# A change to a kernel

A Trainium2 kernel in raw Bass. Each change is traced through the code before it is run; then its result is given, and at the end why.

## The inputs

From the reference program:

~~~python
kernel_name = 'mk_gnn_ffn_d1_gnn_r8_ab3d14'
~~~

The reference program's inputs, by name, type and shape:

~~~text
x: float32 [12500, 256]
src: int32 [212500]
dst: int32 [212500]
L0_gnn_W: float32 [256, 256]
L0_gnn_att_src: float32 [4, 64]
L0_gnn_att_dst: float32 [4, 64]
L0_gnn_bias: float32 [256]
L0_gnn_ln_gamma: float32 [256]
L0_gnn_ln_beta: float32 [256]
L0_ffn_Wr: float32 [256, 8]
L0_ffn_br: float32 [8]
L0_ffn_W1: float32 [8, 256, 512]
L0_ffn_b1: float32 [8, 512]
L0_ffn_W2: float32 [8, 512, 256]
L0_ffn_b2: float32 [8, 256]
L0_ffn_gamma: float32 [256]
L0_ffn_beta: float32 [256]
~~~

## The kernel

This version passes the check below. Parts that the changes do not touch are left out, as marked.

~~~python
from contextlib import ExitStack
import math
import concourse.bass as bass
from concourse import mybir
F32 = mybir.dt.float32
BF16 = mybir.dt.bfloat16
I32 = mybir.dt.int32
U32 = mybir.dt.uint32
ALU = mybir.AluOpType
ACT = mybir.ActivationFunctionType
X = mybir.AxisListType.X
P = 128
TILES = 14
# ... lines 14 to 19 stand in the diff
BIG = 1e30
CAPACITY_FACTOR = 1.25
# ... lines 22 to 29 stand in the diff
    return chunks, steps, blocks, groups
class At:
    def __init__(self, k, mul, off):
        self.k, self.mul, self.off = k, mul, off
    def number(self, lead=0):
        return self.k * self.mul + (self.off + lead)
    def slot(self, lead=0):
        return (self.off + lead) % self.mul
    def landed(self, dmas, lead=0):
        return self.k * (16 * dmas) + 16 * dmas * ((self.off + lead) // self.mul + 1)
class Ticks:
    def __init__(self, sem, names, back):
        self.sem, self.names, self.back, self.at = sem, names.split(), back, 0
        assert len(set(self.names)) == len(self.names)
    def mark(self, name, ins):
        assert self.names[self.at % len(self.names)] == name, (name, self.names[self.at % len(self.names)])
        self.at += 1
        ins.then_inc(self.sem, 1)
    def value(self, name, at, lead=0):
        n = len(self.names)
        return at.k * (n * at.mul) + ((at.off + lead + self.back) * n + self.names.index(name) + 1)
    def wait(self, eng, name, at, lead=0):
        eng.wait_ge(self.sem, self.value(name, at, lead))
    def skip(self, eng, names, at):
        i = self.names.index(names[0])
        assert self.names[i:i + len(names)] == list(names) and self.at % len(self.names) == i
        eng.wait_ge(self.sem, self.value(names[0], at) - 1)
        eng.sem_inc(self.sem, len(names))
        self.at += len(names)
    def credit(self, eng, ahead=()):
        full = self.back - bool(ahead)
        self.at = self.names.index(ahead[0]) if ahead else 0
        eng.sem_inc(self.sem, len(self.names) * full + self.at)
    def rest(self, eng, ahead, then=None):
        n, a = self.names.index(then[0]) if then else len(self.names), self.at
        assert self.names[a - len(ahead):a] == list(ahead)
        if a < n:
            eng.wait_ge(self.sem, len(self.names) * (self.back - 1) + a)
            eng.sem_inc(self.sem, n - a)
        self.at = n if then else 0
def build(nc, x, src_t, dst, W, att_src, att_dst, g_bias, g_gamma, g_beta, Wr, br, W1, b1, W2, b2,
          f_gamma, f_beta, out, N, E):
    D = x.shape[1]
    H, C = att_src.shape
    NE, _, F = W1.shape
    KD, KF = D // P, F // P
    chunks, STEPS, BLOCKS, GROUPS = sizes(N, E)
    HC1 = H * (C + 1)
    ONE, AS, AD = HC1, HC1 + 1, HC1 + 1 + H
    TW = AD + H
    R5 = 1 + H
    SR = R5 * TILES
    SHIFT, HAS = HC1, HC1 + H
    AW = HAS + 1
# ... lines 84 to 89 stand in the diff
            return ctx.enter_context(nc.sbuf_tensor(name, shape, dt))
        def sem(name):
            return ctx.enter_context(nc.semaphore(name))
        bank = [ctx.enter_context(nc.psum_tensor(f"bank{i}", [P, 512], F32)) for i in range(8)]
        table = nc.dram_tensor("table", [BLOCKS * P, TW], F32, kind="Internal").ap()
        x_mid = nc.dram_tensor("x_mid", [XO_ROWS, D], F32, kind="Internal").ap()
# ... lines 96 to 99 left out
        ones = sb("ones", [P, P])
        eps = sb("eps", [P, 1])
        zeros = sb("zeros", [P, D])
        g_aff = sb("g_aff", [P, 3, D])
        f_aff = sb("f_aff", [P, 2, D])
# ... lines 105 to 108 left out
        xT = sb("xT", [P, 2, KD, P])
        st1 = sb("st1", [P, ROWS_RING, 6])
        mv1 = sb("mv1", [P, ROWS_RING, 2])
        y1 = sb("y1", [P, ROWS_RING, 2])
# ... lines 113 to 115 left out
        lows = sb("lows", [1, 3, 256])
# ... lines 117 to 120 left out
        step_tab = sb("step_tab", [P, 2, SCHED], I32)
        w_tab = sb("w_tab", [P, SCHED])
        tot_i = sb("tot_i", [1, 2], I32)
# ... lines 124 to 126 left out
        tab_w = sb("tab_w", [P, 2, TW])
        x_w = sb("x_w", [P, 2, D])
        rows = sb("rows", [P, 2, TILES, TW])
        msg = sb("msg", [P, 2, TILES, HC1])
        oh = sb("oh", [P, 2, TILES, P])
# ... lines 132 to 136 left out
        mask = sb("mask", [P, 2])
# ... lines 138 to 149 left out
        adsh = sb("adsh", [P, 2, 2 * H])
# ... lines 151 to 156 left out
        acc = sb("acc", [P, AW])
        carry = sb("carry", [1, AW])
        r_t = sb("r_t", [1, 1])
        r_m = sb("r_m", [1, 2, H])
        r_d = sb("r_d", [1, 2 * H])
        r_f = sb("r_f", [1, 2 * H])
        r_c = sb("r_c", [1, HC1])
        zs = sb("zs", [P, H])
        ws = sb("ws", [P, H])
        num = sb("num", [P, HC1])
        rden = sb("rden", [P, H])
        o = sb("o", [P, D])
        st2 = sb("st2", [P, 6])
        mv2 = sb("mv2", [P, 2])
        ln2 = sb("ln2", [P, 4])
        m_lhs = sb("m_lhs", [P, 2])
        x_o = sb("x_o", [P, 2, D + 2])
        zrow = sb("zrow", [1, D + 1])
        zcol = sb("zcol", [P, KD])
        wr_sb = sb("wr_sb", [P, KD, NE])
        rt = sb("rt", [1, 16, NE])
        top_i = sb("top_i", [1, NE], U32)
        top_ii = sb("top_ii", [1, NE], I32)
        wtop = sb("wtop", [P, 2])
        w1_sb = sb("w1_sb", [P, 2, KD, F])
        w2_sb = sb("w2_sb", [P, 2, KF, D])
        b1_sb = sb("b1_sb", [P, 2, KF])
        b2_sb = sb("b2_sb", [P, 2, D])
        b2_w = sb("b2_w", [P, D])
        fx = sb("fx", [P, 3, QB, D])
        fst = sb("fst", [P, QB, 6])
        fmv = sb("fmv", [P, QB, 2])
        ft = sb("ft", [P, QB])
# ... lines 190 to 201 stand in the diff
        s_tab = [sem(f"s_tab{i}") for i in range(ROWS_RING)]
        s_pad = sem("s_pad")
        s_sched = sem("s_sched")
        s_idx = [sem(f"s_idx{i}") for i in range(2)]
        s_dst = [sem(f"s_dst{i}") for i in range(2)]
        s_rows = [sem(f"s_rows{i}") for i in range(2)]
# ... lines 208 to 214 stand in the diff
        s_pool = sem("s_pool")
# ... lines 216 to 222 stand in the diff
        p1_pe = Ticks(sem("p1_pe"), "xT rows", 4)
        p1_dve = Ticks(sem("p1_dve"), "stats mv xT", 4)
        p1_act = Ticks(sem("p1_act"), "ln rstd rows logits", 4)
        MSGS = [f"msg{i}" for i in range((TILES - ACT_TILES) // 2)]
        dve2 = Ticks(sem("dve2"), """
            wcur* r_t newseg* r_sc node* r_mn pen* r_d1 r_d RUNMAX self_z LASTMAX self_l ohT0*
            LAST_HI SEL LAST_R LAST_MID MASK LAST_LO ohT*
            NODE_V accshift NOHAS merged0 MTILE merged1 MNODE merged2 AD MAXSELF merged3 ZN mergedshift SHIFT self_d
            HI REST MID LO num0 num1 num2 num3 EDGE_V den ZE rden LE biased0 biased1 D biased2 DMIN biased3
            st msg0 mv msg1 gam msg2 normed msg3 xmid """ + " ".join(MSGS[4:]) + " st_m mv_m", 3)
# ... lines 233 to 238 stand in the diff
        HID = [f"h{i}" for i in range(2 * KF)]
        dve3 = Ticks(sem("dve3"), " ".join(DVE3_A) + " res b2 st2 mv2 " + " ".join(ROOT2) + " gam normed out", 2)
        act3 = Ticks(sem("act3"), " ".join(HID), 2)
        pe3 = Ticks(sem("pe3"), " ".join(HID) + " half xT out", 2)
        sp3 = Ticks(sem("sp3"), "stored", 3)
# ... lines 244 to 250 left out
        psA = [bank[i][:, 0:HC1] for i in (4, 5)]
        psC, psZ = bank[6][0:1, 0:AW], bank[7][0:1, 0:D + 1]
        psF = [bank[i][:, :] for i in (0, 1)]
        psU = [bank[i][:, :] for i in (2, 3, 4, 5)]
        psY = [bank[i][:, :].rearrange("p (q d) -> p q d", d=D) for i in (6, 7)]
        N_ATT = 1 + 4 * KD
# ... lines 257 to 264 stand in the diff
        WTOP = 9
        block = ctx.enter_context(nc.Block())
        def row(v):
            return v.rearrange("(a d) -> a d", a=1)
        def head_cols(ap):
            return ap.rearrange("p (h c) -> p h c", h=H)
        def over(ap, n):
            return ap.unsqueeze(len(ap.shape)).to_broadcast([*ap.shape, n])
        def hold(eng, counted):
# ... lines 274 to 283 stand in the diff
        @block.sync
        def _(sp):
            sp.dma_start(wx[:, :, 0:D], W.rearrange("(k p) n -> p k n", p=P)).then_inc(s_w, 16)
            for i, v in enumerate((att_src, att_dst)):
                sp.dma_start(att[:, i, :], v.rearrange("(a h) c -> a (h c)", a=1).to_broadcast([P, D])).then_inc(s_w, 16)
            for b in range(3):
                sp.dma_start(x_in[:, b, :], x[b * P:(b + 1) * P, :]).then_inc(s_x[b], 16)
            for i, v in enumerate((g_bias, g_gamma, g_beta)):
                sp.dma_start(g_aff[:, i, :], row(v).to_broadcast([P, D])).then_inc(s_w, 16)
            sp.wait_ge(s_setup, 1)
            sp.dma_start(first[:, 0:chunks],
                         dst[0:chunks * CHUNK].rearrange("(a c e) -> a c e", a=1, e=CHUNK)[:, :, 0],
                         allow_slow_non_contiguous=True).then_inc(s_sched, 16)
            sp.wait_ge(s_const, 6)
            pads = [(r, min(P, XO_ROWS - r)) for r in range(N, XO_ROWS, P)]
            for i, (r, n) in enumerate(pads):
                sp.dma_start(x_mid[r:r + n, :], zeros[0:n, :]).then_inc(s_tab[i] if i < ROWS_RING else s_pad, 16)
# ... lines 301 to 332 left out
            def load_window(at, lead):
                slot = at.slot(lead)
                w = sp.value_load(step_tab[0:1, 0, bass.ds(at.number(lead), 1)], min_val=0, max_val=N)
                sp.dma_start(tab_w[:, slot, :], table[bass.ds(w, P), :]).then_inc(s_win[slot], 16)
                sp.dma_start(x_w[:, slot, :], x[bass.ds(w, P), :]).then_inc(s_win[slot], 16)
            def step(at, follows):
                sp.wait_ge(s_rows[at.slot()], at.landed(TILES))
                hold(sp, s_sp_held)
                dve2.wait(sp, "ohT*", at, -1)
                hold(sp, s_sp_held)
                load_edges(at, 2)
                if not follows:
                    load_window(at, 1)
                    sp2.skip(sp, ["stored"], at)
                    return
                dve2.wait(sp, "xmid", at)
                hold(sp, s_sp_held)
                w = sp.value_load(step_tab[0:1, 0, bass.ds(at.number(-1), 1)], min_val=0, max_val=N)
                sp.dma_start(x_mid[bass.ds(w, P), :], x_o[:, at.slot(-1), 0:D]).then_inc(s_mid, 16)
                load_window(at, 1)
# ... lines 353 to 388 stand in the diff
                    at3, at2 = At(k * 2, 3, j), At(k * 3, 2, j)
                    dve3.wait(sp, "out", at2, -1)
                    hold(sp, s_sp_held)
                    load_group(at3, 2)
                    dve3.wait(sp, "out", at2)
                    hold(sp, s_sp_held)
                    sp.dma_start(out[bass.ds(at2.number() * GROUP, GROUP), :].rearrange("(q p) d -> p q d", p=P),
                                 fo[:, at2.slot(), :, :]).then_inc(s_out, 16)
# ... lines 397 to 400 left out
            dve3.wait(sp, "out", last)
            hold(sp, s_sp_held)
            tail = [(r, min(P, N - r)) for r in range((GROUPS - 1) * GROUP, N, P)]
            for q, (r, n) in enumerate(tail):
                sp.dma_start(out[r:r + n, :], fo[0:n, last.slot(), q, :]).then_inc(s_out, 16)
# ... lines 406 to 445 left out
        def _(pe):
# ... lines 447 to 490 left out
            def step(at, follows):
# ... lines 492 to 522 left out
                if follows:
                    act2.wait(pe, "lhs", at)
                    dve2.wait(pe, "mv_m", at, -1)
# ... lines 526 to 532 left out
                for t in range(TILES):
                    mm = pe.matmul(psE[:, t * 6 * H:(t + 1) * 6 * H], ohT[:, s, t, :],
                                   adsh_p[:, :, :].rearrange("p a r -> p (a r)"), start=True, stop=True)
                pe2.mark("expand", mm)
                if follows:
                    dve2.wait(pe, "mergedshift", at)
                    act2.wait(pe, "carry", at, -1)
                    pe2.mark("carry", pe.matmul(psC, sel[:, q:q + 1], acc[:, :], start=True, stop=True))
# ... lines 541 to 561 stand in the diff
                dve3.wait(pe, "xT", at, lead - 2)
                for k in range(KD):
                    for q in range(QB):
                        mm = pe.transpose(psF[k][:, q * P:(q + 1) * P],
                                          fxn[:, at.slot(lead), q, k * P:(k + 1) * P], ident[:, :])
                pe3.mark("xT", mm)
            def group(at):
                dve3.wait(pe, "xT", at, -1)
                for f in range(2 * KF):
                    e, fk = divmod(f, KF)
# ... lines 572 to 582 stand in the diff
                        transpose_rows(at, 1)
                    for f in range(2 * KF):
                        e, fk = divmod(f, KF)
                        if q == 0:
                            act3.wait(pe, HID[f], at)
# ... lines 588 to 600 stand in the diff
            p1_act.credit(act)
            act.wait_ge(s_const, 6)
            act.wait_ge(s_pool, 6)
            with act.Fori(0, BLOCKS // ROWS_RING) as k:
                for j in range(ROWS_RING):
                    at = At(k, ROWS_RING, j)
                    p1_dve.wait(act, "mv", at)
# ... lines 608 to 612 left out
                    p1_pe.wait(act, "rows", at)
# ... lines 614 to 631 left out
            def step(at, follows):
# ... lines 633 to 673 left out
                pe2.wait(act, "carry", at)
                of_last("carry", lambda: act.activation(carry[:, :], psC, ACT.Copy))
                act2.wait(act, "we", at)
                def messages(tiles, name):
                    for t in tiles:
                        for h in range(H):
                            ins = act.activation(head_cols(msg[:, s, t, :])[:, h, :],
                                                 head_cols(rows[:, s, t, 0:HC1])[:, h, :], ACT.Copy,
                                                 scale=we[:, s, t, h:h + 1])
                    act2.mark(name, ins)
                middle = TILES - ACT_TILES // 2
                messages(range(TILES - ACT_TILES, middle), "msgs0")
                dve2.wait(act, "mv", at)
# ... lines 687 to 715 stand in the diff
            def link(ins):
                done[0] += 1
                ins.then_inc(s_setup, 1)
                dve.wait_ge(s_setup, done[0])
# ... lines 720 to 727 left out
            dve.wait_ge(s_once, 1)
# ... lines 729 to 733 left out
            with dve.Fori(0, BLOCKS // ROWS_RING) as k:
                for j in range(ROWS_RING):
                    at = At(k, ROWS_RING, j)
                    dve.wait_ge(s_x[j], at.landed(1))
# ... lines 738 to 742 left out
                    p1_pe.wait(dve, "xT", at, -1)
                    p1_pe.wait(dve, "rows", at, -2)
                    p1_dve.mark("xT", dve.tensor_copy(xT[:, j % 2, :, :], psX[j % 2]))
# ... lines 746 to 748 left out
            link(dve.tensor_scalar(gap[:, :], gap[:, :], 7, None, ALU.arith_shift_right))
            link(dve.tensor_scalar(lows[:, 0, :], gap[:, :], 1.0, None, ALU.add))
            link(dve.memset(lows[:, 1, 0:1], 0.0))
# ... lines 752 to 758 stand in the diff
            link(dve.tensor_copy(s_both[:, :, :], psS[:, :].rearrange("p (a s) -> p a s", a=2)))
            for half in range(2):
                col = s_col[:, half, :]
# ... lines 762 to 800 left out
            def step(at, follows):
                s, q = at.slot(), at.slot(-1)
                mark = dve2.mark
                def own(name, lead=0):
                    dve2.wait(dve, name, at, lead)
# ... lines 806 to 835 left out
                of_last("r_t", lambda: dve.tensor_scalar(r_t[:, :], carry[:, HAS:HAS + 1], BIG, -BIG, ALU.mult, ALU.add))
                next_newseg(at, 1)
                own("r_t")
                of_last("r_sc", lambda: dve.tensor_scalar(r_sc, carry[:, SHIFT:HAS], r_t[:, 0:1], None, ALU.add))
                next_node(at, 1)
                own("r_sc")
                of_last("r_mn", lambda: dve.tensor_tensor(r_mn, r_sc, adsh[0:1, q, H:], ALU.max))
# ... lines 843 to 845 left out
                of_last("r_d", lambda: dve.tensor_tensor(r_d[:, H:], adsh[0:1, q, H:], r_mn, ALU.subtract))
# ... lines 847 to 884 left out
                mark("AD", dve.tensor_copy(adsh[:, s, 0:H], tab_w[:, s, AD:TW]))
# ... lines 886 to 891 left out
                of_last("mergedshift", lambda: dve.tensor_copy(acc[0:1, SHIFT:HAS], r_mn))
                own("ZN")
                mark("SHIFT", dve.scalar_tensor_tensor(out=adsh[:, s, H:], in0=zn[:, :], scalar=NEG_SLOPE, in1=zn[:, :],
                                                       op0=ALU.mult, op1=ALU.max))
# ... lines 896 to 913 left out
                of_last("den", lambda: dve.tensor_scalar(rden[:, :], head_cols(num[:, :])[:, :, C], DEN_EPS, None, ALU.add))
# ... lines 915 to 926 left out
                mark("D", dve.tensor_tensor(le[:, :, :], ze[:, :, :], edge_v[:, :, H:], ALU.subtract))
# ... lines 928 to 941 left out
                of_last("gam", lambda: dve.scalar_tensor_tensor(out=o[:, :], in0=o[:, :], scalar=mv2[:, 0:1],
                                                                in1=g_aff[:, 1, :], op0=ALU.subtract, op1=ALU.mult))
# ... lines 944 to 946 left out
                of_last("normed", lambda: dve.scalar_tensor_tensor(out=o[:, :], in0=o[:, :], scalar=ln2[:, 1:2],
                                                                   in1=g_aff[:, 2, :], op0=ALU.mult, op1=ALU.add))
# ... lines 949 to 952 left out
                of_last("xmid", lambda: dve.scalar_tensor_tensor(out=x_o[:, q, 0:D], in0=o[:, :], scalar=0.0,
                                                                 in1=x_w[:, q, :], op0=ALU.max, op1=ALU.add))
# ... lines 955 to 958 left out
                act2.wait(dve, "ln2", at)
# ... lines 960 to 963 left out
            for stage, name, then in ((next_wcur, "wcur*", "newseg*"), (next_newseg, "newseg*", "node*"),
                                      (next_node, "node*", "pen*"), (next_pen, "pen*", "ohT0*"),
                                      (lambda at, lead: next_ohT(at, lead, 0), "ohT0*", "ohT*"),
                                      (lambda at, lead: next_ohT(at, lead, 1), "ohT*", None)):
# ... lines 968 to 983 stand in the diff
                link(dve.tensor_scalar(rt[:, 14, :], rt[:, src, :], rt[:, 15, 0:1], None, ALU.subtract))
                assert done[0] == N_EXP[exps[0]]
# ... lines 986 to 1003 left out
            link(dve.tensor_reduce(rt[:, 15, 1:2], rt[:, 13, 0:2], X, ALU.add))
            link(dve.reciprocal(rt[:, 15, 2:3], rt[:, 15, 1:2]))
# ... lines 1006 to 1013 stand in the diff
            link(dve.tensor_scalar(b2_w[:, :], b2_sb[:, 0, :], wtop[:, 0:1], None, ALU.mult))
# ... lines 1015 to 1091 stand in the diff
    from concourse.bass_utils import run_bass_kernel_spmd as _run
    N, E = inputs["x"].shape[0], inputs["src"].shape[0]
    chunks, _, blocks, _ = sizes(N, E)
    padded = chunks * CHUNK
    host = {k: _np.ascontiguousarray(v) for k, v in inputs.items()}
    rows = _np.zeros(((blocks + ROWS_RING - 1) * P, host["x"].shape[1]), host["x"].dtype)
# ... lines 1098 to 1117 left out
~~~

## The check

Each version is built for the chip and then run in the instruction-level simulator with its race detector on. The run must end, and the outputs must be finite and agree with the reference within bounds. A version can fail by a data race, a semaphore race, a deadlock, NaN or inf, wrong values, a read of memory that it has not written, or a refusal by the build. The simulator fills memory that was never written with NaN and refuses most reads of bytes that still belong to an earlier tile.

## Change 1, to the kernel above

~~~diff
--- before.py
+++ after.py
@@ -14,6 +14,7 @@
 CUTS = (7, 11)
 ACT_TILES = 4
 CHUNK = TILES * P
+WALK = 10
 ROWS_RING = 4
 NEG_SLOPE, LN_EPS, DEN_EPS = 0.2, 1e-5, 1e-16
 ROOT_SEED = 1597463007.0
@@ -22,8 +23,8 @@
 GROUP = 512
 def sizes(N, E):
     chunks = -(-E // CHUNK)
-    steps = chunks + N // P + 1 + 1
-    steps += 1 - steps % 2
+    steps = chunks + N // P + 1
+    steps = -(-steps // (2 * WALK)) * 2 * WALK + 1
     blocks = -(-(N + 3 * P) // P)
     blocks = -(-blocks // ROWS_RING) * ROWS_RING
     groups = -(-N // GROUP)
@@ -84,6 +85,7 @@
     SCHED = 256
     assert STEPS + 3 <= SCHED and SR <= P and D == H * C
     QB = GROUP // P
+    QL = -(-(N - (GROUPS - 1) * GROUP) // P)
     XO_ROWS = (GROUPS + 1) * GROUP
     with ExitStack() as ctx:
         def sb(name, shape, dt=F32):
@@ -190,12 +192,13 @@
         fv = sb("fv", [P, QB])
         fh = sb("fh", [P, QB])
         fq = sb("fq", [P, QB])
-        fxn = msg[:, :, :, :].rearrange("p a t c -> p (a t c)")[:, 0:2 * QB * D]\
-            .rearrange("p (a q d) -> p a q d", a=2, q=QB)
-        fxT = oh[:, :, :, :].rearrange("p a t c -> p (a t c)")[:, 0:2 * KD * GROUP]\
+        flat_msg = msg[:, :, :, :].rearrange("p a t c -> p (a t c)")
+        n_msg, n_xn = 2 * TILES * HC1, 2 * QB * D
+        assert n_msg - n_xn >= max(TILES * HC1, 2 * KF * GROUP) and TILES * TW >= 2 * KD * GROUP
+        hT = flat_msg[:, 0:2 * KF * GROUP].rearrange("p (f n) -> p f n", f=2 * KF)
+        fxn = flat_msg[:, n_msg - n_xn:].rearrange("p (a q d) -> p a q d", a=2, q=QB)
+        fxT = rows[:, 1, :, :].rearrange("p t c -> p (t c)")[:, 0:2 * KD * GROUP]\
             .rearrange("p (a k n) -> p a k n", a=2, k=KD)
-        hT = rows[:, :, :, :].rearrange("p a t c -> p (a t c)")[:, 0:2 * KF * GROUP]\
-            .rearrange("p (f n) -> p f n", f=2 * KF)
         fo = sb("fo", [P, 2, QB, D])
         s_w = sem("s_w")
         s_x = [sem(f"s_x{i}") for i in range(ROWS_RING)]
@@ -208,7 +211,10 @@
         s_win = [sem(f"s_win{i}") for i in range(2)]
         s_mid = sem("s_mid")
         s_fwr = sem("s_fwr")
-        s_fw = sem("s_fw")
+        s_last_mid = sem("s_last_mid")
+        s_fw1 = [sem(f"s_fw1_{i}") for i in range(2)]
+        s_fb1 = sem("s_fb1")
+        s_fw2 = sem("s_fw2")
         s_fx = [sem(f"s_fx{i}") for i in range(3)]
         s_out = sem("s_out")
         s_const = sem("s_const")
@@ -216,7 +222,10 @@
         s_setup = sem("s_setup")
         s_once = sem("s_once")
         s_exp = sem("s_exp")
-        s_walked = sem("s_walked")
+        s_walked_dve = sem("s_walked_dve")
+        s_walked_act = sem("s_walked_act")
+        s_walked_pe = sem("s_walked_pe")
+        s_nested = sem("s_nested")
         s_granted = sem("s_granted")
         s_dve_held = sem("s_dve_held")
         s_sp_held = sem("s_sp_held")
@@ -233,6 +242,11 @@
         act2 = Ticks(sem("act2"), "asrc oh ln2 y2 lhs rexp carried acc wself oh_b* we carry msgs0 ln1 y1 msgs", 3)
         pe2 = Ticks(sem("pe2"), "agg0 lT agg1 lastT agg nodemax router turned* expand carry", 3)
         sp2 = Ticks(sem("sp2"), "stored", 3)
+        fin = At(0, 1, 0)
+        fin_dve = Ticks(sem("fin_dve"), "r_t r_sc r_mn r_d self_z self_l shift merged mergedshift self_d num den rden "
+                        "biased st mv gam normed xmid st_m mv_m", 0)
+        fin_act = Ticks(sem("fin_act"), "ln2' y2' lhs' rexp carried acc wself ln1 y1 ln2 y2 lhs", 0)
+        fin_pe = Ticks(sem("fin_pe"), "agg", 0)
         ROOT = "v vh seed sq0 t0 r0 sq1 t1 r1 sq2 t2 rstd".split()
         DVE3_A = ["st", "mv"] + ROOT + ["xn", "xT"]
         ROOT2 = [n + "'" for n in ROOT]
@@ -257,8 +271,7 @@
         N_WX = N_ATT + KD
         N_LOWS = N_WX + 9
         N_SETUP = N_LOWS + 1 + 2 * 9
-        N_WALKED = N_SETUP + 2 + 1
-        N_MEAN = N_WALKED + 2
+        N_MEAN = N_SETUP + 2 + 2
         N_EXP = [N_MEAN + 4, N_MEAN + 13, N_MEAN + 20]
         N_TOP = N_EXP[2] + 3
         N_EXPERT = N_TOP + 5
@@ -274,10 +287,13 @@
             eng.sem_inc(counted, 1)
         def walk(eng, total, step):
             step(At(0, 2, 0), False)
-            with eng.Fori(0, (STEPS - 1) // 2) as k:
-                with eng.If(k * 2 + 1 < total):
-                    for j in (1, 2):
-                        step(At(k, 2, j), True)
+            with eng.Fori(0, (STEPS - 1) // 2, WALK) as far:
+                with eng.If(far * 2 + 1 < total):
+                    with eng.Fori(far, far + WALK) as k:
+                        with eng.If(k * 2 + 1 < total):
+                            for j in (1, 2):
+                                step(At(k, 2, j), True)
+                    hold(eng, s_nested)
         def steps_to_run(eng):
             eng.wait_ge(s_sched, 64)
             return eng.value_load(tot_i[0:1, 0:1], min_val=2, max_val=STEPS)
@@ -353,36 +369,42 @@
                 sp.wait_ge(s_mid, at.k * (16 * at.mul) + 16 * at.off)
                 hold(sp, s_sp_held)
                 sp2.skip(sp, ["stored"], at)
+            sp.dma_start(wr_sb[:, :, :], Wr.rearrange("(k p) e -> p k e", p=P)).then_inc(s_fwr, 16)
+            sp.dma_start(rt[:, 0, :], row(br)).then_inc(s_fwr, 16)
+            for i, v in enumerate((f_gamma, f_beta)):
+                sp.dma_start(f_aff[:, i, :], row(v).to_broadcast([P, D])).then_inc(s_fwr, 16)
             sp2.credit(sp)
             load_edges(At(0, 2, 0), 0)
             load_edges(At(0, 2, 0), 1)
             load_window(At(0, 2, 0), 0)
             walk(sp, total, step)
-            for slot in range(2):
-                edges, windows = (total + (3 - slot)) // 2, (total + (2 - slot)) // 2
-                for s, n in ((s_idx, edges * 16), (s_dst, edges * 32), (s_win, windows * 32)):
-                    sp.wait_ge(s[slot], n)
-                    hold(sp, s_sp_held)
-            sp.dma_start(wr_sb[:, :, :], Wr.rearrange("(k p) e -> p k e", p=P)).then_inc(s_fwr, 16)
-            sp.dma_start(rt[:, 0, :], row(br)).then_inc(s_fwr, 16)
-            for i, v in enumerate((f_gamma, f_beta)):
-                sp.dma_start(f_aff[:, i, :], row(v).to_broadcast([P, D])).then_inc(s_fwr, 16)
             def load_group(at, lead):
                 sp.dma_start(fx[:, at.slot(lead), :, :],
                              x_mid[bass.ds(at.number(lead) * GROUP, GROUP), :].rearrange("(q p) d -> p q d", p=P))\
                   .then_inc(s_fx[at.slot(lead)], 16)
             load_group(At(0, 3, 0), 0)
             load_group(At(0, 3, 0), 1)
+            fin_dve.wait(sp, "xmid", fin)
+            hold(sp, s_sp_held)
+            w = sp.value_load(step_tab[0:1, 0, bass.ds(total - 1, 1)], min_val=0, max_val=N)
+            sp.dma_start(x_mid[bass.ds(w, P), :], x_o[:, 0, 0:D]).then_inc(s_last_mid, 16)
+            for slot in range(2):
+                edges, windows = (total + (3 - slot)) // 2, (total + (2 - slot)) // 2
+                for s, n in ((s_idx, edges * 16), (s_dst, edges * 32), (s_win, windows * 32)):
+                    sp.wait_ge(s[slot], n)
+                    hold(sp, s_sp_held)
             sp.wait_ge(s_setup, N_TOP)
-            for i in range(2):
-                e = sp.value_load(top_ii[0:1, i:i + 1], min_val=0, max_val=NE - 1)
+            picked = [sp.value_load(top_ii[0:1, i:i + 1], min_val=0, max_val=NE - 1) for i in range(2)]
+            for i, e in enumerate(picked):
                 sp.dma_start(w1_sb[:, i, :, :],
-                             W1[bass.ds(e, 1), :, :].rearrange("o (k p) f -> p (o k) f", p=P)).then_inc(s_fw, 16)
+                             W1[bass.ds(e, 1), :, :].rearrange("o (k p) f -> p (o k) f", p=P)).then_inc(s_fw1[i], 16)
+                sp.dma_start(b1_sb[:, i, :], b1[bass.ds(e, 1), :].rearrange("o (k p) -> p (o k)", p=P),
+                             allow_slow_non_contiguous=True).then_inc(s_fb1, 16)
+            for i, e in enumerate(picked):
                 sp.dma_start(w2_sb[:, i, :, :],
-                             W2[bass.ds(e, 1), :, :].rearrange("o (k p) f -> p (o k) f", p=P)).then_inc(s_fw, 16)
-                sp.dma_start(b1_sb[:, i, :], b1[bass.ds(e, 1), :].rearrange("o (k p) -> p (o k)", p=P),
-                             allow_slow_non_contiguous=True).then_inc(s_fw, 16)
-                sp.dma_start(b2_sb[:, i, :], b2[bass.ds(e, 1), :].to_broadcast([P, D])).then_inc(s_fw, 16)
+                             W2[bass.ds(e, 1), :, :].rearrange("o (k p) f -> p (o k) f", p=P)).then_inc(s_fw2, 16)
+                sp.dma_start(b2_sb[:, i, :], b2[bass.ds(e, 1), :].to_broadcast([P, D])).then_inc(s_fw2, 16)
+            sp.wait_ge(s_last_mid, 16)
             sp3.credit(sp)
             with sp.Fori(0, (GROUPS - 1) // 6) as k:
                 for j in range(6):
@@ -541,21 +563,6 @@
                 else:
                     pe2.skip(pe, ["carry"], at)
             walk(pe, total, step)
-            pe.wait_ge(s_setup, N_WALKED)
-            pe.wait_ge(s_walked, 3)
-            pe.matmul(psZ, m_lhs[:, 1:2], x_o[:, 1, 0:D + 1], start=False, stop=False, skip_group_check=True)
-            pe.drain().then_inc(s_once, 1)
-            pe.wait_ge(s_setup, N_MEAN)
-            for k in range(KD):
-                mm = pe.matmul(bank[0][:, k:k + 1], zrow[0:1, k * P:(k + 1) * P], ones[0:1, 0:1], start=True, stop=True)
-            mm.then_inc(s_once, 1)
-            pe.wait_ge(s_setup, N_MEAN + 1)
-            pe.wait_ge(s_fwr, 64)
-            for k in range(KD):
-                mm = pe.matmul(bank[1][0:1, 0:NE], zcol[:, k:k + 1], wr_sb[:, k, :], start=(k == 0), stop=(k == KD - 1))
-            mm.then_inc(s_once, 1)
-            pe.wait_ge(s_setup, N_TOP)
-            pe.matmul(bank[2][:, 0:2], ones[0:1, :], rt[0:1, WTOP, 0:2], start=True, stop=True).then_inc(s_once, 1)
             pe3.credit(pe, ahead=["xT"])
             def transpose_rows(at, lead):
                 dve3.wait(pe, "xn", at, lead - 1)
@@ -572,11 +579,14 @@
                     u = psU[f % len(psU)]
                     g = f - len(psU)
                     act3.wait(pe, HID[g], at, 0 if g >= 0 else -1)
+                    if fk == 0:
+                        pe.wait_ge(s_fw1[e], 16)
                     for k in range(KD):
                         mm = pe.matmul(u, w1_sb[:, e, k, fk * P:(fk + 1) * P], fxT[:, at.slot(), k, :],
                                        start=(k == 0), stop=(k == KD - 1))
                     pe3.mark(HID[f], mm)
                 dve3.wait(pe, "res", at, -1)
+                pe.wait_ge(s_setup, N_EXPERT)
                 for q in range(QB):
                     if q == QB // 2:
                         pe3.mark("half", mm)
@@ -588,13 +598,57 @@
                         mm = pe.matmul(psY[q // 2][:, q % 2, :], hT[:, f, q * P:(q + 1) * P], w2_sb[:, e, fk, :],
                                        start=(f == 0), stop=(f == 2 * KF - 1))
                 pe3.mark("out", mm)
-            pe.wait_ge(s_setup, N_EXPERT)
+            def last_group(at):
+                n = QL * P
+                dve3.wait(pe, "xT", at, -1)
+                for f in range(2 * KF):
+                    e, fk = divmod(f, KF)
+                    g = f - len(psU)
+                    act3.wait(pe, HID[g], at, 0 if g >= 0 else -1)
+                    for k in range(KD):
+                        mm = pe.matmul(psU[f % len(psU)][:, 0:n], w1_sb[:, e, k, fk * P:(fk + 1) * P],
+                                       fxT[:, at.slot(), k, 0:n], start=(k == 0), stop=(k == KD - 1))
+                    pe3.mark(HID[f], mm)
+                pe3.skip(pe, ["half", "xT"], at)
+                dve3.wait(pe, "res", at, -1)
+                for q in range(QL):
+                    for f in range(2 * KF):
+                        e, fk = divmod(f, KF)
+                        if q == 0:
+                            act3.wait(pe, HID[f], at)
+                        mm = pe.matmul(psY[q // 2][:, q % 2, :], hT[:, f, q * P:(q + 1) * P], w2_sb[:, e, fk, :],
+                                       start=(f == 0), stop=(f == 2 * KF - 1))
+                pe3.mark("out", mm)
+            pe.drain().then_inc(s_walked_pe, 1)
+            pe.wait_ge(s_walked_act, 1)
+            pe.wait_ge(s_walked_dve, 1)
+            for t in range(TILES):
+                mm = pe.matmul(psA[0], oh[:, 0, t, :], msg[:, 0, t, :], start=(t == 0), stop=(t == TILES - 1))
+            fin_pe.mark("agg", mm)
+            fin_act.wait(pe, "lhs'", fin)
+            pe.matmul(psZ, m_lhs[:, 1:2], x_o[:, 1, 0:D + 1], start=False, stop=False, skip_group_check=True)
             transpose_rows(At(0, 2, 0), 0)
             pe3.rest(pe, ["xT"])
+            fin_dve.wait(pe, "mv_m", fin)
+            fin_act.wait(pe, "lhs", fin)
+            pe.matmul(psZ, m_lhs[:, 0:1], x_o[:, 0, 0:D + 1], start=False, stop=False, skip_group_check=True)
+            pe.drain().then_inc(s_once, 1)
+            pe.wait_ge(s_setup, N_MEAN)
+            for k in range(KD):
+                mm = pe.matmul(bank[3][:, k:k + 1], zrow[0:1, k * P:(k + 1) * P], ones[0:1, 0:1], start=True, stop=True)
+            mm.then_inc(s_once, 1)
+            pe.wait_ge(s_setup, N_MEAN + 1)
+            pe.wait_ge(s_fwr, 64)
+            for k in range(KD):
+                mm = pe.matmul(bank[4][0:1, 0:NE], zcol[:, k:k + 1], wr_sb[:, k, :], start=(k == 0), stop=(k == KD - 1))
+            mm.then_inc(s_once, 1)
+            pe.wait_ge(s_setup, N_TOP)
+            pe.matmul(bank[5][:, 0:2], ones[0:1, :], rt[0:1, WTOP, 0:2], start=True, stop=True).then_inc(s_once, 1)
+            pe.wait_ge(s_setup, N_TOP + 1)
             with pe.Fori(0, (GROUPS - 1) // 2) as k:
                 for j in range(2):
                     group(At(k, 2, j))
-            group(At(0, 2, GROUPS - 1))
+            last_group(At(0, 2, GROUPS - 1))
         @block.scalar
         def _(act):
             act.preload_act_table_set("natural_log_exp_and_others")
@@ -687,29 +741,52 @@
                 root(0, mv2[:, 1:2])
                 messages(range(middle, TILES), "msgs")
             walk(act, total, step)
-            act.wait_ge(s_setup, N_WALKED)
-            act.activation(ln2[:, 2:3], x_o[:, 1, D + 1:D + 2], ACT.Ln, bias=eps[:, 0:1]).then_inc(s_walked, 1)
-            act.wait_ge(s_walked, 1)
-            act.activation(ln2[:, 3:4], ln2[:, 2:3], ACT.Exp, scale=-0.5).then_inc(s_walked, 1)
-            act.wait_ge(s_walked, 2)
-            act.activation(m_lhs[:, 1:2], mask[:, 1:2], ACT.Copy, scale=ln2[:, 3:4]).then_inc(s_walked, 1)
+            act.drain().then_inc(s_walked_act, 1)
+            act.wait_ge(s_walked_dve, 1)
+            act.wait_ge(s_walked_pe, 1)
+            fin_act.mark("ln2'", act.activation(ln2[:, 2:3], x_o[:, 1, D + 1:D + 2], ACT.Ln, bias=eps[:, 0:1]))
+            fin_act.wait(act, "ln2'", fin)
+            fin_act.mark("y2'", act.activation(ln2[:, 3:4], ln2[:, 2:3], ACT.Exp, scale=-0.5))
+            fin_act.wait(act, "y2'", fin)
+            fin_act.mark("lhs'", act.activation(m_lhs[:, 1:2], mask[:, 1:2], ACT.Copy, scale=ln2[:, 3:4]))
+            fin_dve.wait(act, "r_d", fin)
+            fin_act.mark("rexp", act.activation(r_f[:, :], r_d[:, :], ACT.Exp))
+            fin_act.wait(act, "rexp", fin)
+            for h in range(H):
+                ins = act.activation(head_cols(r_c[:, :])[:, h, :], head_cols(carry[:, 0:HC1])[:, h, :],
+                                     ACT.Copy, scale=r_f[:, h:h + 1])
+            fin_act.mark("carried", ins)
+            fin_pe.wait(act, "agg", fin)
+            fin_act.mark("acc", act.activation(acc[:, 0:HC1], psA[0], ACT.Copy))
+            fin_dve.wait(act, "self_d", fin)
+            fin_act.mark("wself", act.activation(ws[:, :], zs[:, :], ACT.Exp))
+            fin_dve.wait(act, "mv", fin)
+            fin_act.mark("ln1", act.activation(ln2[:, 0:1], mv2[:, 1:2], ACT.Ln, bias=eps[:, 0:1]))
+            fin_act.wait(act, "ln1", fin)
+            fin_act.mark("y1", act.activation(ln2[:, 1:2], ln2[:, 0:1], ACT.Exp, scale=-0.5))
+            fin_dve.wait(act, "mv_m", fin)
+            fin_act.mark("ln2", act.activation(ln2[:, 2:3], x_o[:, 0, D + 1:D + 2], ACT.Ln, bias=eps[:, 0:1]))
+            fin_act.wait(act, "ln2", fin)
+            fin_act.mark("y2", act.activation(ln2[:, 3:4], ln2[:, 2:3], ACT.Exp, scale=-0.5))
+            fin_act.wait(act, "y2", fin)
+            fin_act.mark("lhs", act.activation(m_lhs[:, 0:1], mask[:, 0:1], ACT.Copy, scale=ln2[:, 3:4]))
             for n in N_EXP:
                 act.wait_ge(s_setup, n)
                 act.activation(rt[:, 13, :], rt[:, 14, :], ACT.Exp).then_inc(s_exp, 1)
             act3.credit(act)
-            def group(at):
+            def group(at, n):
                 for f in range(2 * KF):
                     e, fk = divmod(f, KF)
                     pe3.wait(act, HID[f], at)
                     if f == 0:
                         pe3.wait(act, "out", at, -1)
-                    act3.mark(HID[f], act.activation(hT[:, f, :], psU[f % len(psU)], ACT.Gelu,
+                    act3.mark(HID[f], act.activation(hT[:, f, 0:n], psU[f % len(psU)][:, 0:n], ACT.Gelu,
                                                      bias=b1_sb[:, e, fk:fk + 1]))
-            act.wait_ge(s_fw, 128)
+            act.wait_ge(s_fb1, 32)
             with act.Fori(0, (GROUPS - 1) // 2) as k:
                 for j in range(2):
-                    group(At(k, 2, j))
-            group(At(0, 2, GROUPS - 1))
+                    group(At(k, 2, j), GROUP)
+            group(At(0, 2, GROUPS - 1), QL * P)
         @block.vector
         def _(dve):
             done = [0]
@@ -752,7 +829,7 @@
             link(dve.tensor_tensor_scan(lows[:, 1, 1:256], lows[:, 0, 0:255], zeros[0:1, 0:255], 0.0, ALU.add, ALU.add))
             link(dve.scalar_tensor_tensor(out=lows[:, 2, :], in0=lows[:, 1, :], scalar=-float(P), in1=first[:, 0:256],
                                           op0=ALU.mult, op1=ALU.add))
-            link(dve.tensor_scalar(tot_i[:, 0:1], lows[:, 1, chunks:chunks + 1], 1.0, None, ALU.add))
+            link(dve.tensor_scalar(tot_i[:, 0:1], lows[:, 1, chunks:chunks + 1], 0.0, None, ALU.add))
             link(dve.tensor_scalar(tot_i[:, 0:1], tot_i[:, 0:1], 1, None, ALU.bitwise_or))
             assert done[0] == N_LOWS
             dve.wait_ge(s_once, 2)
@@ -968,16 +1045,154 @@
                 stage(start, 0)
                 dve2.rest(dve, [name], [then] if then else None)
             walk(dve, total, step)
-            link(dve.drain())
-            assert done[0] == N_WALKED
+            def normalise(at, at3, lead):
+                s = at.slot(lead)
+                dve.wait_ge(s_fx[at3.slot(lead)], at3.landed(1, lead))
+                rstd_of(at, lead - 1, ["st", "mv"] + ROOT, lambda q: fx[:, at3.slot(lead), q, :], QB)
+                for q in range(QB):
+                    ins = dve.tensor_scalar(fxn[:, s, q, :], fx[:, at3.slot(lead), q, :], fmv[:, q, 0:1],
+                                            ft[:, q:q + 1], ALU.subtract, ALU.mult)
+                dve3.mark("xn", ins)
+            def move_transposed(at, lead):
+                s = at.slot(lead)
+                pe3.wait(dve, "xT", at, lead - 1)
+                for k in range(KD):
+                    ins = dve.tensor_copy(fxT[:, s, k, :], psF[k])
+                dve3.mark("xT", ins)
+            def rstd_of(at, lead, names, rows_of, n_q):
+                def own(name):
+                    dve3.wait(dve, name, at, lead)
+                for q in range(n_q):
+                    ins = dve.bn_stats(fst[:, q, :], rows_of(q))
+                dve3.mark(names[0], ins)
+                own(names[0])
+                hold(dve, s_dve_held)
+                for q in range(n_q):
+                    ins = dve.bn_aggr(fmv[:, q, :], fst[:, q, :])
+                dve3.mark(names[1], ins)
+                own(names[1])
+                dve3.mark(names[2], dve.tensor_scalar(fv[:, :], fmv[:, :, 1], LN_EPS, None, ALU.add))
+                dve3.mark(names[3], dve.tensor_scalar(fh[:, :], fmv[:, :, 1], LN_EPS, -0.5, ALU.add, ALU.mult))
+                own(names[2])
+                dve3.mark(names[4], dve.tensor_scalar(ft[:, :].bitcast(I32), fv[:, :].bitcast(I32), -0.5,
+                                                      ROOT_SEED, ALU.mult, ALU.add))
+                own(names[4])
+                for n in range(5, 14, 3):
+                    dve3.mark(names[n], dve.tensor_tensor(fq[:, :], ft[:, :], ft[:, :], ALU.mult))
+                    own(names[n])
+                    dve3.mark(names[n + 1], dve.tensor_tensor(fq[:, :], fq[:, :], fh[:, :], ALU.mult))
+                    own(names[n + 1])
+                    dve3.mark(names[n + 2], dve.scalar_tensor_tensor(out=ft[:, :], in0=fq[:, :], scalar=1.5,
+                                                                     in1=ft[:, :], op0=ALU.add, op1=ALU.mult))
+                    own(names[n + 2])
+            def group(at, at3, n_q, more):
+                s = at.slot()
+                y = fo[:, s, 0:n_q, :]
+                def own(name):
+                    dve3.wait(dve, name, at)
+                if more:
+                    normalise(at, at3, 1)
+                    move_transposed(at, 1)
+                else:
+                    dve3.skip(dve, DVE3_A, at)
+                pe3.wait(dve, "out", at)
+                sp3.wait(dve, "stored", at, -2)
+                for i in range(0, n_q, 2):
+                    n = min(2, n_q - i)
+                    ins = dve.tensor_tensor(y[:, i:i + n, :], psY[i // 2][:, 0:n, :], fxn[:, s, i:i + n, :], ALU.add)
+                dve3.mark("res", ins)
+                own("res")
+                dve3.mark("b2", dve.tensor_tensor(y, y, b2_w[:, :].unsqueeze(1).to_broadcast([P, n_q, D]), ALU.add))
+                own("b2")
+                rstd_of(at, 0, ["st2", "mv2"] + ROOT2, lambda q: y[:, q, :], n_q)
+                for q in range(n_q):
+                    ins = dve.scalar_tensor_tensor(out=y[:, q, :], in0=y[:, q, :], scalar=fmv[:, q, 0:1],
+                                                   in1=f_aff[:, 0, :], op0=ALU.subtract, op1=ALU.mult)
+                dve3.mark("gam", ins)
+                own("gam")
+                for q in range(n_q):
+                    ins = dve.scalar_tensor_tensor(out=y[:, q, :], in0=y[:, q, :], scalar=ft[:, q:q + 1],
+                                                   in1=f_aff[:, 1, :], op0=ALU.mult, op1=ALU.add)
+                dve3.mark("normed", ins)
+                own("normed")
+                dve3.mark("out", dve.tensor_tensor(y, y, fx[:, at3.slot(), 0:n_q, :], ALU.add))
+            def own(name):
+                fin_dve.wait(dve, name, fin)
+            dve.drain().then_inc(s_walked_dve, 1)
+            dve.wait_ge(s_walked_act, 1)
+            dve.wait_ge(s_walked_pe, 1)
+            mark, r_sc, r_mn = fin_dve.mark, r_m[:, 0, :], r_m[:, 1, :]
+            mark("r_t", dve.tensor_scalar(r_t[:, :], carry[:, HAS:HAS + 1], BIG, -BIG, ALU.mult, ALU.add))
+            own("r_t")
+            mark("r_sc", dve.tensor_scalar(r_sc, carry[:, SHIFT:HAS], r_t[:, 0:1], None, ALU.add))
+            own("r_sc")
+            mark("r_mn", dve.tensor_tensor(r_mn, r_sc, adsh[0:1, 0, H:], ALU.max))
+            own("r_mn")
+            dve.tensor_tensor(r_d[:, 0:H], r_sc, r_mn, ALU.subtract)
+            mark("r_d", dve.tensor_tensor(r_d[:, H:], adsh[0:1, 0, H:], r_mn, ALU.subtract))
+            mark("self_z", dve.tensor_tensor(zs[:, :], tab_w[:, 0, AS:AD], tab_w[:, 0, AD:TW], ALU.add))
+            own("self_z")
+            mark("self_l", dve.scalar_tensor_tensor(out=zs[:, :], in0=zs[:, :], scalar=NEG_SLOPE, in1=zs[:, :],
+                                                    op0=ALU.mult, op1=ALU.max))
+            mark("shift", dve.tensor_copy(acc[:, SHIFT:HAS], adsh[:, 0, H:]))
+            dve3.credit(dve, ahead=DVE3_A)
+            normalise(At(0, 2, 0), At(0, 3, 0), 0)
+            fin_act.wait(dve, "acc", fin)
+            own("shift")
+            for h in range(H):
+                row_h = head_cols(acc[0:1, 0:HC1])[:, h, :]
+                ins = dve.scalar_tensor_tensor(out=row_h, in0=row_h, scalar=r_f[:, H + h:H + h + 1],
+                                               in1=head_cols(r_c[:, :])[:, h, :], op0=ALU.mult, op1=ALU.add)
+            mark("merged", ins)
+            mark("mergedshift", dve.tensor_copy(acc[0:1, SHIFT:HAS], r_mn))
+            own("mergedshift")
+            mark("self_d", dve.tensor_tensor(zs[:, :], zs[:, :], acc[:, SHIFT:HAS], ALU.subtract))
+            fin_act.wait(dve, "wself", fin)
+            for h in range(H):
+                ins = dve.scalar_tensor_tensor(out=head_cols(num[:, :])[:, h, :],
+                                               in0=head_cols(tab_w[:, 0, 0:HC1])[:, h, :], scalar=ws[:, h:h + 1],
+                                               in1=head_cols(acc[:, 0:HC1])[:, h, :], op0=ALU.mult, op1=ALU.add)
+            mark("num", ins)
+            own("num")
+            mark("den", dve.tensor_scalar(rden[:, :], head_cols(num[:, :])[:, :, C], DEN_EPS, None, ALU.add))
+            own("den")
+            mark("rden", dve.reciprocal(rden[:, :], rden[:, :]))
+            own("rden")
+            for h in range(H):
+                c = slice(h * C, (h + 1) * C)
+                ins = dve.scalar_tensor_tensor(out=o[:, c], in0=head_cols(num[:, :])[:, h, 0:C],
+                                               scalar=rden[:, h:h + 1], in1=g_aff[:, 0, c], op0=ALU.mult, op1=ALU.add)
+            mark("biased", ins)
+            own("biased")
+            mark("st", dve.bn_stats(st2[:, :], o[:, :]))
+            own("st")
+            hold(dve, s_dve_held)
+            mark("mv", dve.bn_aggr(mv2[:, 0:2], st2[:, :]))
+            own("mv")
+            mark("gam", dve.scalar_tensor_tensor(out=o[:, :], in0=o[:, :], scalar=mv2[:, 0:1], in1=g_aff[:, 1, :],
+                                                 op0=ALU.subtract, op1=ALU.mult))
+            own("gam")
+            fin_act.wait(dve, "y1", fin)
+            mark("normed", dve.scalar_tensor_tensor(out=o[:, :], in0=o[:, :], scalar=ln2[:, 1:2], in1=g_aff[:, 2, :],
+                                                    op0=ALU.mult, op1=ALU.add))
+            own("normed")
+            mark("xmid", dve.scalar_tensor_tensor(out=x_o[:, 0, 0:D], in0=o[:, :], scalar=0.0, in1=x_w[:, 0, :],
+                                                  op0=ALU.max, op1=ALU.add))
+            own("xmid")
+            mark("st_m", dve.bn_stats(st2[:, :], x_o[:, 0, 0:D]))
+            own("st_m")
+            hold(dve, s_dve_held)
+            mark("mv_m", dve.bn_aggr(x_o[:, 0, D:D + 2], st2[:, :]))
+            move_transposed(At(0, 2, 0), 0)
+            dve3.rest(dve, DVE3_A)
             dve.wait_ge(s_once, 3)
             link(dve.tensor_copy(zrow[:, :], psZ))
             link(dve.tensor_scalar(zrow[:, 0:D], zrow[:, 0:D], zrow[:, D:D + 1], 1.0 / N, ALU.subtract, ALU.mult))
             assert done[0] == N_MEAN
             dve.wait_ge(s_once, 4)
-            link(dve.tensor_copy(zcol[:, :], bank[0][:, 0:KD]))
+            link(dve.tensor_copy(zcol[:, :], bank[3][:, 0:KD]))
             dve.wait_ge(s_once, 5)
-            link(dve.tensor_tensor(rt[:, 1, :], bank[1][0:1, 0:NE], rt[:, 0, :], ALU.add))
+            link(dve.tensor_tensor(rt[:, 1, :], bank[4][0:1, 0:NE], rt[:, 0, :], ALU.add))
             exps = [0]
             def softmax(src, to):
                 link(dve.tensor_reduce(rt[:, 15, 0:1], rt[:, src, :], X, ALU.max))
@@ -1006,8 +1221,8 @@
             link(dve.tensor_scalar(rt[:, WTOP, 0:2], rt[:, 13, 0:2], rt[:, 15, 2:3], None, ALU.mult))
             assert done[0] == N_TOP
             dve.wait_ge(s_once, 6)
-            link(dve.tensor_copy(wtop[:, :], bank[2][:, 0:2]))
-            dve.wait_ge(s_fw, 128)
+            link(dve.tensor_copy(wtop[:, :], bank[5][:, 0:2]))
+            dve.wait_ge(s_fw2, 64)
             for i in range(2):
                 flat = w2_sb[:, i, :, :].rearrange("p k d -> p (k d)")
                 link(dve.tensor_scalar(flat, flat, wtop[:, i:i + 1], None, ALU.mult))
@@ -1015,77 +1230,10 @@
             link(dve.scalar_tensor_tensor(out=b2_w[:, :], in0=b2_sb[:, 1, :], scalar=wtop[:, 1:2], in1=b2_w[:, :],
                                           op0=ALU.mult, op1=ALU.add))
             assert done[0] == N_EXPERT
-            dve3.credit(dve, ahead=DVE3_A)
-            def normalise(at, at3, lead):
-                s = at.slot(lead)
-                dve.wait_ge(s_fx[at3.slot(lead)], at3.landed(1, lead))
-                rstd_of(at, lead - 1, ["st", "mv"] + ROOT, lambda q: fx[:, at3.slot(lead), q, :])
-                for q in range(QB):
-                    ins = dve.tensor_scalar(fxn[:, s, q, :], fx[:, at3.slot(lead), q, :], fmv[:, q, 0:1],
-                                            ft[:, q:q + 1], ALU.subtract, ALU.mult)
-                dve3.mark("xn", ins)
-                pe3.wait(dve, "xT", at, lead - 1)
-                for k in range(KD):
-                    ins = dve.tensor_copy(fxT[:, s, k, :], psF[k])
-                dve3.mark("xT", ins)
-            def rstd_of(at, lead, names, rows_of):
-                def own(name):
-                    dve3.wait(dve, name, at, lead)
-                for q in range(QB):
-                    ins = dve.bn_stats(fst[:, q, :], rows_of(q))
-                dve3.mark(names[0], ins)
-                own(names[0])
-                hold(dve, s_dve_held)
-                for q in range(QB):
-                    ins = dve.bn_aggr(fmv[:, q, :], fst[:, q, :])
-                dve3.mark(names[1], ins)
-                own(names[1])
-                dve3.mark(names[2], dve.tensor_scalar(fv[:, :], fmv[:, :, 1], LN_EPS, None, ALU.add))
-                dve3.mark(names[3], dve.tensor_scalar(fh[:, :], fmv[:, :, 1], LN_EPS, -0.5, ALU.add, ALU.mult))
-                own(names[2])
-                dve3.mark(names[4], dve.tensor_scalar(ft[:, :].bitcast(I32), fv[:, :].bitcast(I32), -0.5,
-                                                      ROOT_SEED, ALU.mult, ALU.add))
-                own(names[4])
-                for n in range(5, 14, 3):
-                    dve3.mark(names[n], dve.tensor_tensor(fq[:, :], ft[:, :], ft[:, :], ALU.mult))
-                    own(names[n])
-                    dve3.mark(names[n + 1], dve.tensor_tensor(fq[:, :], fq[:, :], fh[:, :], ALU.mult))
-                    own(names[n + 1])
-                    dve3.mark(names[n + 2], dve.scalar_tensor_tensor(out=ft[:, :], in0=fq[:, :], scalar=1.5,
-                                                                     in1=ft[:, :], op0=ALU.add, op1=ALU.mult))
-                    own(names[n + 2])
-            def group(at, at3):
-                s = at.slot()
-                y = fo[:, s, :, :]
-                def own(name):
-                    dve3.wait(dve, name, at)
-                normalise(at, at3, 1)
-                pe3.wait(dve, "out", at)
-                sp3.wait(dve, "stored", at, -2)
-                for i in range(2):
-                    ins = dve.tensor_tensor(y[:, 2 * i:2 * i + 2, :], psY[i], fxn[:, s, 2 * i:2 * i + 2, :], ALU.add)
-                dve3.mark("res", ins)
-                own("res")
-                dve3.mark("b2", dve.tensor_tensor(y, y, b2_w[:, :].unsqueeze(1).to_broadcast([P, QB, D]), ALU.add))
-                own("b2")
-                rstd_of(at, 0, ["st2", "mv2"] + ROOT2, lambda q: y[:, q, :])
-                for q in range(QB):
-                    ins = dve.scalar_tensor_tensor(out=y[:, q, :], in0=y[:, q, :], scalar=fmv[:, q, 0:1],
-                                                   in1=f_aff[:, 0, :], op0=ALU.subtract, op1=ALU.mult)
-                dve3.mark("gam", ins)
-                own("gam")
-                for q in range(QB):
-                    ins = dve.scalar_tensor_tensor(out=y[:, q, :], in0=y[:, q, :], scalar=ft[:, q:q + 1],
-                                                   in1=f_aff[:, 1, :], op0=ALU.mult, op1=ALU.add)
-                dve3.mark("normed", ins)
-                own("normed")
-                dve3.mark("out", dve.tensor_tensor(y, y, fx[:, at3.slot(), :, :], ALU.add))
-            normalise(At(0, 2, 0), At(0, 3, 0), 0)
-            dve3.rest(dve, DVE3_A)
             with dve.Fori(0, (GROUPS - 1) // 6) as k:
                 for j in range(6):
-                    group(At(k * 3, 2, j), At(k * 2, 3, j))
-            group(At(0, 2, GROUPS - 1), At(0, 3, GROUPS - 1))
+                    group(At(k * 3, 2, j), At(k * 2, 3, j), QB, True)
+            group(At(0, 2, GROUPS - 1), At(0, 3, GROUPS - 1), QL, False)
 def kernel(**inputs):
     import numpy as _np
     import concourse.bacc as _bacc
~~~

### Trace

1. Inventory in diff order.
   - `WALK = 10`; `sizes` rounds `steps` up to a multiple of 20, plus 1.
   - `QL` is the row-block count of the last group.
   - `hT` and `fxn` become views of `msg`, and `fxT` a view of `rows[:, 1]`.
   - `s_fw` splits into `s_fw1[2]`, `s_fb1` and `s_fw2`. `s_last_mid`, three `s_walked_*` and `s_nested` are new.
   - `fin_dve`, `fin_act` and `fin_pe` are tick lists with back 0. `N_WALKED` goes.
   - `walk` becomes two nested loops.
   - SP loads router weights before the walk and groups 0 and 1 right after it, stores the last window separately, then loads weights.
   - PE gets a final tail, banks 3, 4, 5 for small products, and `last_group`.
   - ACT and DVE get the final tail; ACT's `group` takes a width.
   - `tot_i` adds 0 instead of 1.
   - DVE's `group` takes `n_q, more`.

2. Do the views fit? `psY` places two `D`-wide blocks in a 512-column bank, so D=256, KD=2, QB=4. With H=4 as an example, HC1=260, so `flat_msg` is 2*14*260=7280 and `fxn` is [5232, 7280). Slot 0 of `msg` is [0, 3640). The assert `n_msg - n_xn >= max(TILES * HC1, 2 * KF * GROUP)` keeps `fxn` clear of both slot 0 and `hT`. TW=269 gives 3766 against 2048 for `fxT`. The asserts hold these statically.

3. Is the last step always slot 0? `bitwise_or` 1 makes total odd, so index total-1 is even: slot 0, predecessor slot 1. The tail uses `oh[:, 0]`, `msg[:, 0]`, `tab_w[:, 0]`, `x_w[:, 0]`, and the late mean uses `x_o[:, 1]`. Consistent.

4. Walk trips. `(STEPS - 1) // 2` is a multiple of 10. For far=0 the inner k runs 0..9, giving steps 1..20. Both `If` tests use `k*2+1 < total`; total=3 runs steps 1, 2 only. A middle trip has far=10, k=13, steps 27 and 28. The last step run is total-1. `hold` ends in `eng.sem_inc(counted, 1)`, and no printed line waits on `s_nested`. Whether `Fori` takes register bounds is builder behaviour and not judged.

5. Does `fxn` overwrite `msg` slot 1 while it is read? DVE waits `s_walked_act` and `s_walked_pe`, each carried by a drain. The Trainium skill states that a drain waits for the engine to be fully idle, so the increments are real completions. PE's new agg reads only slot 0. `hT` overwrites slot 0 on ACT, which has already waited `fin_pe` "agg".

6. `fxT` lies over `rows` slot 1. Readers (ACT and DVE messages of step total-2) are drained. Whether Pool gathers ahead into that slot is in left-out lines; no printed line shows such a gather, so nothing is built on it.

7. Does `fin` "xmid" overwrite `x_o[:, 0]` while the store of window total-3 still reads it? No `sp2` wait is in the tail. That store is issued in SP step total-2, and the step's `sp.wait_ge(s_mid, ...)` follows: with k=0, off=1 the value is 16, the first store. SP then finishes the walk and issues `load_group(At(0, 3, 0), 0)`; DVE waits `s_fx[0]` inside `normalise`, which stands before "xmid" in DVE's stream. Thus the store completed first. PE's own read of that slot is drained.

8. Groups 0 and 1 are read from `x_mid[0:1024]` before the last window's store. Can they overlap? The earlier stores have all passed `s_mid`. `(GROUPS - 1) // 6` trips of six, followed by group GROUPS-1, cover every group only when GROUPS is 1 mod 6; seven groups put N above 3072. The last window then should lie near N, well above 1024, though its exact table values are left out. Group 2 onwards is loaded after `sp.wait_ge(s_last_mid, 16)`.

9. Tick order. ACT marks ln2', y2', lhs', rexp, carried, acc, wself, ln1, y1, ln2, y2, lhs: the declared list. DVE marks r_t through mv_m in the declared order. With back 0, `value` is index+1, so "acc" is 6. The wait on "acc" therefore also covers "carried", and `own("mergedshift")` covers "self_l" and "merged".

10. Cycle check. SP loads before waiting "xmid". DVE `normalise` needs only `s_fx[0]`. PE issues agg before its "xn" wait. ACT needs r_d, then agg, then self_d. DVE waits "acc" after `normalise`. Then mv_m, ACT lhs, PE `psZ` and drain raise `s_once` to the 3 DVE awaits. Every wait has an earlier source.

11. Setup counts. Formerly N_WALKED = N_SETUP+3 and N_MEAN two later; the drain link is gone, so N_SETUP+4 holds. N_EXPERT = N_TOP+5: wtop, two w2 scales, two b2_w links.

12. Banks. `psA[0]` is bank 4; ACT reads it for "acc" before DVE can finish merging, well before PE writes bank 4 after N_MEAN+1. `zcol` uses bank 3 and `wtop` bank 5; PE waits N_TOP+1 before `psU` reuses banks 2..5. Banks 0 and 1 hold transposes, copied out after mv_m; the group's next transpose waits `dve3` "xT". Bank 7 is read into zrow before N_EXPERT, which PE awaits before `psY`.

13. Credits. `dve3.credit` adds one round n, the ahead marks add len(DVE3_A), and `rest` brings it to 2n. Group 0's "res" at lead -1 is at most 2n. `pe3` ends likewise at 2n after `rest(["xT"])`.

14. Weights. PE waits `s_fw1[e]` at fk==0, ACT `s_fb1` 32, DVE `s_fw2` 64 for two w2 plus two b2. `last_group` lacks the w1 wait, but follows group trips in PE order when GROUPS > 1. `s_fwr` 64 is awaited by PE before bank 4, and DVE reads `rt[:, 0]` after `s_once` 5, which comes later.

15. Last group. PE marks HIDs, skips half and xT, marks out; DVE skips DVE3_A. `rstd_of` reads all of `fmv[:, :, 1]` while only QL columns are fresh; the remainder were written by earlier groups and are finite. The load of group GROUPS now has no printed waiter; nothing later reads or rewrites that slot.

16. Values. The tail repeats the step's arithmetic: carry, r_f merge, shift, self weight, normalisation, `x_mid` store and masked mean. The padding step for an even count is stored through the same path as an ordinary window, as the older count also did for odd ones.

17. Weighing. No fault follows from the printed lines. The riskiest access is DVE's write of `x_o[:, 0]` against the walk's store, ordered through `s_fx[0]`; next is `fxT` over `rows`, with Pool's lines unseen. The forecast is a pass.

Verdict before the run: it passes the check (chance of passing: 75 in 100).

### Result

The version passed the check. It also gave the right result on a Trainium2 chip.

## Why change 1 passed

A near version failed with a data race:

~~~text
PsumBankConflict: PSUM bank conflict (core 0): DVE READ(bank0) and the earlier PE WRITE(bank0) both use PSUM bank 0, partitions 0-31, and nothing orders them: the earlier instruction is PE instruction #7581 and engine DVE is only synchronized with PE instructions through #7576.
Prior Instruction I-1589 :  PE Matmult out=[dt.float32@bank0_set+384:[[512, 128], [1, 128]]] in=[dt.float32@ident_set:[[128, 128], [1, 128]], dt.float32@msg_set+6000:[[7280, 128], [1, 128]]] start_tensor_calc=True stop_tensor_calc=True is_transpose=True tile_size=(128, 128) tile_position=(0, 0) 
[cut]
~~~

From that version to this one:

~~~diff
--- before.py
+++ after.py
@@ -628,5 +628,4 @@
             fin_act.wait(pe, "lhs'", fin)
             pe.matmul(psZ, m_lhs[:, 1:2], x_o[:, 1, 0:D + 1], start=False, stop=False, skip_group_check=True)
-            pe3.credit(pe, ahead=["xT"])
             transpose_rows(At(0, 2, 0), 0)
             pe3.rest(pe, ["xT"])
~~~

The fragile place is the hand-over of `psF` from PE to DVE in the tail. DVE copies it in `move_transposed(At(0, 2, 0), 0)` behind `pe3.wait(dve, "xT", at, lead - 1)`. Let n be the number of `pe3` names, 2KF+3. The wait value is n+2KF+2. `pe3.credit(pe, ahead=["xT"])` adds n+2KF+1, so only the mark on the last transpose can meet the wait. The passing version runs that credit once, right after PE's `walk`.

The near version keeps that line and repeats it before `transpose_rows`. The count is then 2n+4KF+2, past the wait value before any transpose finishes. The message fits: PE's transpose reads `msg_set+6000`, which is 5232+3*256, the `fxn` block q=3, k=0, and writes bank 0 at column 384. DVE is synchronized only through #7576, before #7581. The DVE instruction is cut from the message; it is likely the first `psF` copy.

The deciding rule comes from the code's tick arithmetic: the credits together must leave the count short of the awaited mark, here by one. The Trainium skill (PSUM — Partial Sum Buffer) adds that a TensorE write and a VectorE read of one bank and quadrant at the same time collide on hardware. A chip run of the near version: not run.

The trace in hindsight. Step 13 comes nearest: it counts `pe3` to 2n after `rest(["xT"])`, which holds with a single credit. It never sets the credit n+2KF+1 against DVE's wait n+2KF+2. Step 12 says of the copy out of banks 0 and 1 only "copied out after mv_m", without the `pe3` wait that orders the copy.

Step 4 is false in "Both `If` tests use `k*2+1 < total`": the outer one tests `far * 2 + 1 < total`. Its trips are still right.

Step 2's HC1=260 was an example; the 7280 in the message confirms it. Step 6 (Pool's gathers into `rows`) and step 8 (window values) rested on left-out lines. The pass shows no fault there in the run made, and settles the `Fori` register bounds that step 4 left open.

To carry over. When a change moves the first round of a credited semaphore into a new tail, add up every credit on it and check that the sum stays below the first real wait, so that only the producer's mark can meet it.
